# A change to a kernel

A Trainium2 kernel in raw Bass. Each change is traced through the code before it is run; then its result is given, and at the end why.

## The inputs

From the reference program:

~~~python
kernel_name = 'mk_xattn_seq_d2_seqx_r2_ca45b9'
~~~

The reference program's inputs, by name, type and shape:

~~~text
x: float32 [8, 512, 512]
ctx_1024: float32 [8, 512, 512]
L0_xattn_Wq: float32 [512, 512]
L0_xattn_Wk: float32 [512, 512]
L0_xattn_Wv: float32 [512, 512]
L1_xattn_gq: float32 [512]
L1_xattn_bq: float32 [512]
L1_xattn_gkv: float32 [512]
L1_xattn_bkv: float32 [512]
L1_xattn_Wq: float32 [512, 512]
L1_xattn_Wkv: float32 [512, 1024]
L1_xattn_Wproj: float32 [512, 512]
L1_xattn_bproj: float32 [512]
L1_xattn_gm: float32 [512]
L1_xattn_bm: float32 [512]
L1_xattn_W1: float32 [512, 2048]
L1_xattn_b1: float32 [2048]
L1_xattn_W2: float32 [2048, 512]
L1_xattn_b2: float32 [512]
~~~

## The kernel

This version passes the check below. Parts that the changes do not touch are left out, as marked.

~~~python
import numpy as np
import concourse.bass as bass
from concourse import mybir
F32 = mybir.dt.float32
F32R = mybir.dt.float32r
ACT = mybir.ActivationFunctionType
ALU = mybir.AluOpType
AX = mybir.AxisListType
P = 128
T = 512
D = 512
F = 2048
B = 8
NH = 16
DK = D // NH
FC = D // P
TC = T // P
HC = F // P
G = P // DK
SCALE = float(DK) ** -0.5
EPS = 1e-5
KQ = 3 * DK
KM = KQ + 1
VW = 2 * DK + 1
CH = NH * TC
NP = B + 1
STACK_DMAS = 4
PLACE_DMAS = 2
# ... lines 29 to 38 stand in the diff
    return 1 if kind in COST else 4
class Plan:
    def __init__(self):
        self.ticks = 0
        self.s_at, self.t_at, self.pv_at = {}, {}, {}
        self.fill = {}
        self.tick_of_s, self.tick_of_pv = {}, {}
        self.bursts = {}
        self.units, self.no, self.ends, self.hi_no = [], {}, {}, {}
        self.his = 0
        self.build()
    def unit_number(self, u):
        if u not in self.no:
            self.no[u] = len(self.units)
            self.units.append(u)
            if u[0] in ("a", "k", "q", "v", "ht"):
                self.hi_no[u] = self.his
                self.his += 1
        return self.no[u]
    def spread(self, ticks, units, front=False, behind=False):
        todo = [(u, i, COST.get(u[0], 12.0) / parts_of(u[0])) for u in units for i in range(parts_of(u[0]))]
        places = [(t, p) for t in ticks for p in ((0,) if front else (2,) if behind else (0, 1, 2))]
        total, done, at = sum(x[2] for x in todo), 0.0, 0
        for u, i, cost in todo:
            self.unit_number(u)
            at = min(len(places) - 1, int((done + cost / 2) * len(places) / total))
            t, p = places[at]
            self.fill.setdefault((t, p), []).append((*u, i))
            done += cost
            if i == parts_of(u[0]) - 1:
                self.ends[u] = (t, p)
    def core(self, first, last, tick):
        for s in range(first, last):
            at = tick + s - first
            self.s_at[at], self.t_at[at + SHIFT], self.pv_at[at + WEIGH] = s, s, s
            self.tick_of_s[s], self.tick_of_pv[s] = at, at + WEIGH
    def build(self):
        spread = self.spread
        for t, units in enumerate(([("a", 0, c) for c in range(FC)], [("a", 1, c) for c in range(FC)],
                                   [("k", 0, 0)], [("q", 0, 0)], [("v", 0, 0), ("v", 0, 1)],
                                   [("v", 0, 2), ("v", 0, 3)])):
            spread([t], units, front=True)
        t0 = PRE
        self.core(0, CH, t0)
        spread(range(t0, t0 + 9), [(kind, 0, g) for g in range(1, G) for kind in "kq"])
        def keys_values(b):
            units = []
            for c in range(4):
                units += [("k", b + 1, c), ("v", b + 1, c)]
                if b + 1 < B:
                    units.append(("a", 3 + b, c))
            return units
        early = [("a", 2, c) for c in range(FC)]
        for b in range(6):
            early += keys_values(b)
        drained = t0 + CH + WEIGH
        spread(range(t0 + 9, drained), early)
        late = keys_values(6) + keys_values(7)
        gap = drained
        spread([gap], [("tg", 0, g) for g in range(G - 1)] + late[:5], front=True)
        spread([gap + 1], [("tg", 0, G - 1)] + late[5:7], front=True)
        spread([gap + 2], late[7:9], front=True)
        spread([gap + 3], late[9:12], front=True)
        spread([gap + 4], [("a", 10, c) for c in range(FC)], front=True)
        spread([gap + 5], late[12:13], front=True)
        spread([gap + 6], [("q", 1, 0)], front=True)
        spread([gap + 7], late[13:15], front=True)
        self.gap = gap
        self.base = {n: gap + 8 + (n - 1) * CH for n in range(1, NP + 1)}
        self.core(CH, NP * CH, self.base[1])
        queries = [("q", 1, g) for g in range(1, G)] + late[15:] + [("a", 11, c) for c in range(FC)]
        for n in range(2, NP):
            for g in range(G):
                queries.append(("q", n, g))
# ... lines 113 to 119 stand in the diff
            return [("hid", n, 4 * group + c) for c in range(4)]
        def burst(tick, n, group, units):
            self.bursts.setdefault(tick, []).append((n, group))
            spread([tick], units, front=True)
        for n in range(2, NP + 1):
            at, old, new = base[n], n - 2, n - 1
            tail = n == NP
            outs = [("out", new, t) for t in range(TC)]
# ... lines 128 to 135 stand in the diff
                spread([drain + 3], turns, front=True)
                spread([drain + 4], hidden(new, 0), front=True)
                burst(drain + 5, new, 0, hidden(new, 1))
                burst(drain + 6, new, 1, second(new, 0))
                spread([drain + 7], hidden(new, 2), front=True)
                burst(drain + 8, new, 2, second(new, 1))
                spread([drain + 9], hidden(new, 3), front=True)
                burst(drain + 10, new, 3, second(new, 2))
                spread([drain + 11], second(new, 3), front=True)
# ... lines 145 to 164 stand in the diff
NO = PLAN.no
TICKS = PLAN.ticks
def listed(pairs):
    out = {}
    for t, x in pairs:
        out.setdefault(t, []).append(x)
    return out
EVACUATED = {}
for _u in PLAN.units:
    _t, _p = PLAN.ends[_u]
    EVACUATED.setdefault((_t + (_p == 2), _p == 1), []).append(_u)
NORMS = [("y", b) for b in range(B)] + [("x", b) for b in range(B)] + [("h", n) for n in range(1, NP)]
NORM_NO = {u: i for i, u in enumerate(NORMS)}
# ... lines 178 to 183 stand in the diff
    return ("a", 2 + b if kind == "y" else 10 + b, FC - 1)
def ready(*u):
    return NO[u] + 1
def emptied(*u):
# ... lines 188 to 202 stand in the diff
    return tuple(at), at[-1], (at[-1],) * 4
def norm_tables():
    stats, deviations, scales = [], [], []
    for u in NORMS:
        a, b, c = norm_ticks(*u)
        stats += [(at, (*u, t)) for t, at in enumerate(a)]
        deviations.append((b, u))
# ... lines 210 to 218 stand in the diff
    return g == G - 1 and n in (0, NP - 1)
INVERTS, JOINS = [], []
for _n in range(NP):
    for _g in range(G):
        _at = group_tick(_n, _g)
        if is_last_group(_n, _g):
            INVERTS += [(_at + 1, (_n, _g, s)) for s in range(4)]
            JOINS += [(_at + 1, (_n, _g, s)) for s in range(4)]
        elif _g == G - 1:
# ... lines 228 to 232 left out
INVERTS, JOINS = listed(INVERTS), listed(JOINS)
WHOLE = ["wk", "wv", "wq"]
WHOLE_LOAD = {"wk": 0, "wv": PRE + 3, "wq": PRE + 11}
WHOLE_HI = listed([(PRE + 1, "wk"), (PRE + 5, "wv"), (PRE + 14, "wq")])
WHOLE_LO = listed([(PRE + 1 + c // 2, ("wk", c)) for c in range(FC)] + [(PRE + 5 + c // 2, ("wv", c))
                  for c in range(FC)] + [(PRE + 14 + c // 2, ("wq", c)) for c in range(FC)])
PIECES = 16
# ... lines 240 to 246 stand in the diff
B2_SUMS = listed([(norm_ticks("h", n)[2][0] + 1, n) for n in range(1, NP)])
def sync_tables():
    heads, rows, places, values, stores, stage, first, second, res, outs = ([] for _ in range(10))
    for h in range(NP * NH):
        at = PLAN.tick_of_s[h * TC]
        n, g = h // NH, h % NH // G
        stored = max(PLAN.end("k", n, g), PLAN.end("q", n, g)) + 1
        heads.append((max(at - STACK_AHEAD, stored), h))
        rows.append((at + TC, h))
        at = PLAN.tick_of_pv[h * TC + TC - 1]
        places.append((at + (4 if h % G == 0 else 1), h))
    for n in range(NP):
        for g in range(G):
            at = PLAN.tick_of_pv[n * CH + g * G * TC] - 12
            values.append((max(at, max(PLAN.end("v", n, c) for c in range(TC)) + 1), (n, g)))
    for u in PLAN.units:
        if u[0] in ("k", "q", "v"):
            stores.append((PLAN.end(*u) + 1, u))
# ... lines 265 to 271 stand in the diff
            freed = PLAN.end("hid", before // HC + 1, before % HC) + 1 if before >= 0 else PLAN.base[1] + 56
            first.append((max(freed, PLAN.base[n + 1] - 8), (n, c)))
        for group in range(4):
            before = n * 4 + group - 1 - 4
# ... lines 276 to 282 stand in the diff
        else:
            outs += [(PLAN.end("y2", n, 12 + t) + 1, (n, t)) for t in range(TC)]
    return [listed(x) for x in (heads, rows, places, values, stores, stage, first, second, res, outs)]
HEADS, ROWS, PLACES, VALUES, STORES, STAGE_LOADS, W1_LOADS, W2_LOADS, RES_LOADS, OUT_STORES = sync_tables()
def by_vector(j):
    h, c = divmod(j, TC)
    return (TC - 1) * h + (c if c >= POOL_CHUNK else c + 1)
def xattn_program(nc, x, ctx, l0wq, l0wk, l0wv, wq, wk, wv, wo, w1, w2, cols, bproj, b2, ident, out):
    def scratch(name, shape):
        return nc.dram_tensor(name, shape, F32, kind="Internal").ap()
    kd = scratch("k_scratch", (NP, D, 2, T))
    qd = scratch("q_scratch", (NP, D, 2, T))
    vd = scratch("v_scratch", (NP, G, P, TC, G * VW))
    w1d = scratch("w1_scratch", (HC, P, FC * 2 * P))
    w2d = scratch("w2_scratch", (HC, P, 2 * D))
    place = [-(-nc.sbuf_base // 64) * 64]
    def sb(name, shape, dt, at=None):
# ... lines 300 to 324 left out
    mv = sb("mv", [P, 2, TC, 2], F32)
    var_e = sb("var_e", [P, TC], F32)
    rstd = sb("rstd", [P, 2, TC], F32)
    m_mean = sb("m_mean", [P, TC], F32)
    shift = sb("shift", [P, 2, TC], F32)
# ... lines 330 to 334 left out
    wo_s = sb("wo_s", [P, 2, FC, D], F32R)
    oT_at = place[0]
    oT = sb("oT", [P, 2, FC, T], F32R)
# ... lines 338 to 343 left out
    ht = sb("ht", [P, TC, D], F32)
    hT_at = place[0]
    hT = sb("hT", [P, 2, FC, T], F32R)
    g_at = place[0]
    g_s = sb("g_s", [P, 2, 2, 4, T], F32R)
    h_at = place[0]
    h_st = sb("h_st", [P, 2, 4, T], F32)
    w1_at = place[0]
    w1_r = sb("w1_r", [P, 4, FC, 2, P], F32R)
# ... lines 353 to 355 left out
    xres = [xres_a, xres_b]
    l0wk_s = sb("l0wk_s", [P, 2, FC, D], F32R, at=wo_at)
    l0wv_s = sb("l0wv_s", [P, 2, FC, D], F32R, at=oT_at)
    l0wq_s = sb("l0wq_s", [P, 2, FC, D], F32R, at=hT_at)
    wq_s = sb("wq_s", [P, 2, FC, D], F32R, at=hT_at)
    wk_s = sb("wk_s", [P, 2, FC, D], F32R, at=w1_at)
    wv_s = sb("wv_s", [P, 2, FC, D], F32R, at=w2_at)
    l0wk_raw = sb("l0wk_raw", [P, FC, D], F32, at=tgt2_at)
    l0wq_raw = sb("l0wq_raw", [P, FC, D], F32, at=p_at)
    l0wv_raw = sb("l0wv_raw", [P, FC, D], F32, at=p_at + 4 * TC * T)
    whole_raw = sb("whole_raw", [P, FC, D], F32, at=tgt2_at)
# ... lines 367 to 371 left out
    xt0 = sb("xt0", [P, TC, D], F32, at=ht_at)
    wo_raw = sb("wo_raw", [P, FC, D], F32, at=ht_at)
    aT = sb("aT", [P, 2, 2, FC, T], F32R, at=g_at)
    stage = sb("stage", [P, 2, TC, D], F32, at=h_at)
    def col(k, c):
        return col_s[:, FC * k + c:FC * k + c + 1]
    ps_s = nc.alloc_psum_tensor("ps_s", [P, 2, T], F32)
    ps_t = nc.alloc_psum_tensor("ps_t", [P, 2, T], F32)
    ps_o = nc.alloc_psum_tensor("ps_o", [P, 2, T], F32)
# ... lines 381 to 383 left out
    sem = nc.alloc_semaphore
# ... lines 385 to 400 left out
    wo_split = sem("wo_split")
    unit_ready = sem("unit_ready")
# ... lines 403 to 424 left out
    join_own = sem("join_own")
    o_joined = sem("o_joined")
    x_summed = sem("x_summed")
    x0_summed = sem("x0_summed")
    ln_var = sem("ln_var")
    ln_eps = sem("ln_eps")
    ln_rstd = sem("ln_rstd")
# ... lines 432 to 439 stand in the diff
    b2_summed = sem("b2_summed")
# ... lines 441 to 446 stand in the diff
        return dram[b].rearrange("(c p) d -> p c d", p=P)
    def staged_src(kind, b):
        return rows(ctx if kind == "y" else x, b)
    whole_dram = {"wk": wk, "wv": wv, "wq": wq}
    whole_s = {"wk": wk_s, "wv": wv_s, "wq": wq_s}
    def piece_view(i, a):
        if i < PIECES // 2:
            return piece_out[:, i % 2].rearrange("p c (k a j) -> p c k a j", k=FC, a=2)[:, :, :, a]
        return piece_out[:, i % 2].rearrange("p c (a j) -> p c a j", a=2)[:, :, a]
    def piece_in(i):
# ... lines 457 to 462 stand in the diff
    def _(sp):
        def load_stack(h):
            n, g, k = h // NH, h % NH // G, h % G
            own = slice(h % NH * DK, h % NH * DK + DK)
            if h >= G:
                sp.wait_ge(t_ready, (h - G) * TC + TC)
# ... lines 469 to 473 left out
            for dst, src in ((q_st[0:2 * DK, k], qd[n, own]), (k_st[0:2 * DK, k], k_hi),
                             (q_st[2 * DK:KQ, k], qd[n, own, 0]), (k_st[2 * DK:KQ, k], kd[n, own, 1])):
                sp.dma_start(dst.bitcast(F32), src).then_inc(stack_loaded[k], 16)
# ... lines 477 to 481 left out
        def place_head(h):
            j, done = h % G, h // G
            q = slice(j * DK, j * DK + DK)
            sp.wait_ge(o_moved, h + 1)
            if done:
                sp.wait_ge(o_joined, done)
# ... lines 488 to 501 left out
        def store(kind, n, i):
            sp.wait_ge(evacuated, ready(kind, n, i))
# ... lines 504 to 512 left out
        def load_stage(kind, b):
            i = STAGE_NO[kind, b]
            if i >= 2:
                sp.wait_ge(unit_ready, ready(*transposed(*STAGED[i - 2])))
            sp.dma_start(stage[:, i % 2], staged_src(kind, b)).then_inc(stage_loaded[i % 2], 16)
# ... lines 518 to 524 left out
        def load_piece(i):
# ... lines 526 to 529 left out
            src = w1 if i < PIECES // 2 else w2
            c = 2 * (i % (PIECES // 2))
            sp.dma_start(piece_raw[:, i % 2], src[c:c + 2].rearrange("c p e -> p c e"))\
                .then_inc(piece_loaded[i % 2], 16)
        def store_piece(i):
            sp.wait_ge(piece_split, i + 1)
            dst = w1d if i < PIECES // 2 else w2d
            c = 2 * (i % (PIECES // 2))
            sp.dma_start(dst[c:c + 2].rearrange("c p e -> p c e"), piece_out[:, i % 2].bitcast(F32))\
                .then_inc(piece_stored[i % 2], 16)
        def load_residual(n):
            if n >= 3:
                sp.wait_ge(out_stored[n % 2], 16 * ((n - 1) // 2))
            elif n == 1:
                for s in range(2):
                    sp.wait_ge(v_stored[s], 16 * (NP * TC // 2))
            else:
                for s in range(2):
                    sp.wait_ge(kq_stored[s], 16 * (NP * G))
            sp.dma_start(xres[n % 2][:], rows(x, n - 1)).then_inc(res_loaded[n % 2], 16)
        def store_out(n, t):
            if t < 0:
                sp.wait_ge(evacuated, ready("y2", n, 15))
                sp.dma_start(rows(out, n - 1), xres[n % 2][:]).then_inc(out_stored[n % 2], 16)
            else:
                sp.wait_ge(evacuated, ready("y2", n, 12 + t))
                sp.dma_start(rows(out, n - 1)[:, t], xres[n % 2][:, t]).then_inc(out_stored[n % 2], 16)
# ... lines 557 to 559 left out
        sp.dma_start(xt0[:], rows(x, 0)).then_inc(x0_loaded, 16)
# ... lines 561 to 565 left out
        for tick in range(TICKS):
            for h in ROWS.get(tick, []):
                load_row(h)
            for u in STORES.get(tick, []):
                store(*u)
            for h in HEADS.get(tick, []):
                load_stack(h)
            for h in PLACES.get(tick, []):
                place_head(h)
            for n, g in VALUES.get(tick, []):
                load_values(n, g)
            for n in RES_LOADS.get(tick, []):
                load_residual(n)
            for n, t in OUT_STORES.get(tick, []):
                store_out(n, t)
            for kind, b in STAGE_LOADS.get(tick, []):
                load_stage(kind, b)
            if tick == PRE:
# ... lines 584 to 592 left out
            if tick == WO_AT - 4:
                sp.wait_ge(unit_ready, ready("a", 10, FC - 1))
                sp.dma_start(wo_raw[:], wo).then_inc(wo_loaded, 16)
        last = NP - 1
# ... lines 597 to 599 left out
    def _(pe):
        def transposes(u, src):
            for t in range(TC):
                ins = nc.tensor.transpose(bank(u)[:, t * P:t * P + P], src(t), id_s[:])
            ins.then_inc(unit_ready, 1)
        def part(kind, n, c, i):
# ... lines 606 to 608 left out
            if kind == "a":
                if n in (1, 10):
                    src = xt0
                else:
                    src = stage[:, (STAGE_NO["y", max(0, n - 2)] if n < 10 else STAGE_NO["x", n - 10]) % 2]
                if c == 0:
                    if n == 0:
                        pe.wait_ge(stage_loaded[0], 16)
# ... lines 617 to 627 stand in the diff
                pe.wait_ge(o_joined, c + 1)
                transposes(u, lambda t: o_l0[:, c, t * P:t * P + P])
# ... lines 630 to 636 stand in the diff
                act = (1 if kind == "q" else 0) if n == 0 else (9 if kind == "q" else 1) + n
                if c == 0:
                    pe.wait_ge(evacuated, ready("a", act, i))
                src = aT[:, act % 2]
                if n == 0:
                    w = {"k": l0wk_s, "q": l0wq_s, "v": l0wv_s}[kind]
                    if i == 0 and c == 0:
# ... lines 644 to 648 left out
                if kind == "v":
                    lhs, rhs = [src[:, a, i, c * P:c * P + P] for a in range(2)], [w[:, b, i] for b in range(2)]
                else:
                    lhs, rhs = [w[:, a, i, c * P:c * P + P] for a in range(2)], [src[:, b, i] for b in range(2)]
            elif kind == "out":
                if c == 0 and i == 0:
                    pe.wait_ge(o_joined, (n + 1) * G)
                    if n == 1:
                        pe.wait_ge(wo_split, 1)
                lhs, rhs = [oT[:, a, i, c * P:c * P + P] for a in range(2)], [wo_s[:, b, i] for b in range(2)]
            elif kind == "hid":
# ... lines 660 to 662 left out
                if c == 0:
                    pe.wait_ge(evacuated, ready("ht", n, i))
                lhs, rhs = [w1_r[:, j % 4, i, a] for a in range(2)], [hT[:, b, i] for b in range(2)]
            else:
                group, t = divmod(c, TC)
                done = GELU_NO[n, group]
                if t == 0:
                    if i == 0:
                        pe.wait_ge(g_split, done + 1)
                    pe.wait_ge(w2_loaded[i], 16 * ((n - 1) * 4 + group + 1))
                lhs = [g_s[:, done % 2, a, i, t * P:t * P + P] for a in range(2)]
                rhs = [w2_r[:, i, b] for b in range(2)]
            for m, (a, b) in enumerate(((0, 0), (0, 1), (1, 0))):
                ins = nc.tensor.matmul(bank(u), lhs[a], rhs[b], start=(i == 0 and m == 0), stop=(i == 3 and m == 2))
            if i == 3:
                ins.then_inc(unit_ready, 1)
        def fill(tick, at):
            for kind, n, c, i in PLAN.fill.get((tick, at), []):
                part(kind, n, c, i)
        pe.wait_ge(ident_loaded, 16)
        for tick in range(TICKS):
            s = PLAN.s_at.get(tick)
# ... lines 685 to 693 left out
            s = PLAN.t_at.get(tick)
# ... lines 695 to 708 left out
            s = PLAN.pv_at.get(tick)
            if s is not None:
                h, c = divmod(s, TC)
                group = h // G
                if c == 0:
                    if h >= 2:
                        pe.wait_ge(o_moved, h - 1)
                    if h % G == 0:
                        pe.wait_ge(v_loaded[group % 2], 16 * (group // 2 + 1))
# ... lines 718 to 721 left out
                for m, src in enumerate((p_hi, p_lo)):
                    ins = nc.tensor.matmul(ps_o[0:VW, h % 2], v_s[:, group % 2, c, h % G], src[:, c],
                                           start=(c == 0 and m == 0), stop=(c == TC - 1 and m == 1))
                ins.then_inc(pv_done, 1)
            fill(tick, 2)
    @block.scalar
    def _(act):
        def plain(u, dst, src):
            act.wait_ge(unit_ready, NO[u] + 1)
            act.activation(dst, src, ACT.Identity).then_inc(hi_ready, 1)
        def affine(u, dst, gain, bias, c):
            act.wait_ge(unit_ready, NO[u] + 1)
            act.activation(dst, bank(u), ACT.Identity, bias=col(bias, c), scale=col(gain, c))
            act.activation(bank(u), bank(u), ACT.Identity, bias=col(bias, c), scale=col(gain, c))\
                .then_inc(hi_ready, 1)
        def evacuate(kind, n, c):
            u = (kind, n, c)
            if kind == "a":
                dst = aT[:, n % 2, 0, c]
                if n < 2:
                    plain(u, dst, bank(u))
                else:
                    if n == 2 and c == 0:
                        act.wait_ge(const_loaded, 48)
                    affine(u, dst, *((GKV, BKV) if n < 10 else (GQ, BQ)), c)
            elif kind == "ht":
                affine(u, hT[:, 0, c], GM, BM, c)
            elif kind in ("k", "q"):
# ... lines 750 to 753 left out
            elif kind == "v":
# ... lines 755 to 758 left out
        def load_w1(n, c):
            i = (n - 1) * HC + c
            if i >= 4:
                act.wait_ge(unit_ready, ready("hid", (i - 4) // HC + 1, (i - 4) % HC))
            elif i == 0:
                act.wait_ge(unit_ready, ready("k", NP - 1, G - 1))
# ... lines 765 to 767 left out
                .then_inc(w1_loaded[i % 4], 16)
        def load_w2(n, group, c):
            i = (n - 1) * 4 + group
            if c == 0:
                if i:
                    act.wait_ge(unit_ready, ready("y2", (i - 1) // 4 + 1, (i - 1) % 4 * 4 + 3))
                else:
# ... lines 775 to 791 stand in the diff
        for tick in range(TICKS):
            for u in EVACUATED.get((tick, False), []):
                evacuate(*u)
# ... lines 795 to 801 stand in the diff
                c = s % TC
                act.wait_ge(t_ready, s + 1)
                if s >= TC:
                    act.wait_ge(pv_done, s + 1 - TC)
                if s == 0:
                    act.wait_ge(l0_split, 3)
                act.activation(p_hi[:, c], ps_t[:, c % 2], ACT.Exp, scale=SCALE)
                whole = ps_t[:, c % 2]
                if c == POOL_CHUNK:
                    whole = p_full[:]
                    if s >= TC:
                        act.wait_ge(p_pool_split, s // TC)
# ... lines 814 to 819 stand in the diff
                act.wait_ge(pv_done, s + 1)
                if h >= 2:
                    act.wait_ge(o_placed[(h - 2) % G], ((h - 2) // G + 1) * (16 * PLACE_DMAS))
                act.activation(o_raw[0:VW, h % 2], ps_o[0:VW, h % 2], ACT.Identity).then_inc(o_moved, 1)
            for n, c in W1_LOADS.get(tick, []):
# ... lines 825 to 833 stand in the diff
                l0_weights("l0wq", l0wq_s, l0wq_raw)
            if tick == 2:
                l0_weights("l0wv", l0wv_s, l0wv_raw)
            for name in WHOLE_HI.get(tick, []):
                if name == "wq":
                    act.wait_ge(unit_ready, ready("q", 0, G - 1))
                act.wait_ge(whole_loaded, 16 * (WHOLE.index(name) + 1))
                act.activation(whole_s[name][:, 0], whole_raw[:], ACT.Identity).then_inc(whole_hi, 1)
    @block.vector
    def _(dve):
        def low(u, dst, hi, view=lambda b: b):
            dve.wait_ge(hi_ready, PLAN.hi_no[u] + 1)
            dve.tensor_tensor(dst, view(bank(u)), hi.bitcast(F32), ALU.subtract).then_inc(evacuated, 1)
        def evacuate(kind, n, c):
# ... lines 848 to 850 left out
            elif kind == "ht":
                low(u, hT[:, 1, c], hT[:, 0, c])
            elif kind in ("k", "q"):
                j = KQ_NO[u] % 2
                low(u, kq_out[:, j, 1], kq_out[:, j, 0])
            elif kind == "v":
# ... lines 857 to 859 left out
            elif kind == "tg":
                dve.wait_ge(unit_ready, NO[u] + 1)
# ... lines 862 to 865 left out
            elif kind == "out":
                if c == 0:
                    dve.wait_ge(res_summed, n)
                dve.wait_ge(unit_ready, NO[u] + 1)
                dve.tensor_tensor(xres[n % 2][:, c], bank(u), xres[n % 2][:, c], ALU.add).then_inc(evacuated, 1)
            elif kind == "hid":
                done = GELU_NO[n, c // 4]
                if c % 4 == 0 and done >= 2:
                    dve.wait_ge(g_split, done - 1)
                dve.wait_ge(unit_ready, NO[u] + 1)
                dve.tensor_scalar(h_st[:, done % 2, c % 4], bank(u), col_s[:, 6 * FC + c:6 * FC + c + 1], None,
                                  ALU.add).then_inc(evacuated, 1)
            else:
                if c < TC:
                    dve.wait_ge(b2_summed, n)
# ... lines 881 to 890 stand in the diff
                dve.wait_ge(evacuated, ready("out", i, t))
            elif t == 0:
                if kind == "y":
                    dve.wait_ge(stage_loaded[STAGE_NO[kind, i] % 2], 16 * (STAGE_NO[kind, i] // 2 + 1))
                elif i:
                    dve.wait_ge(x_summed, i)
                else:
                    for r in range(TC):
                        dve.tensor_tensor(xt0[:, r], xt0[:, r], tgt2[:, r], ALU.add).then_inc(x0_summed, 1)
                    dve.wait_ge(x0_summed, TC)
            dve.bn_stats(stats[:, t], src[:, t])
            if t < TC - 1:
# ... lines 903 to 920 stand in the diff
                for j in range(G):
                    dve.wait_ge(o_placed[j], (done + 1) * (16 * PLACE_DMAS))
                dve.transpose(rs_t[:], rs[:]).then_inc(inv_own, 1)
            elif step == 1:
                dve.wait_ge(inv_own, done * 2 + 1)
                sums = rs_t[:].rearrange("p (b e) -> p b e", e=DK)[:, :, 0]
                dve.reciprocal(rinv[:], sums).then_inc(inv_own, 1)
            elif step == 2:
                dve.wait_ge(inv_own, done * 2 + 2)
                dve.tensor_copy(rs_t[:].rearrange("p (b e) -> p b e", e=DK),
                                rinv[:].unsqueeze(2).broadcast_to([P, T // DK, DK])).then_inc(inv_copied, 1)
            else:
                dve.wait_ge(inv_copied, done + 1)
                dve.transpose(rs[:], rs_t[:]).then_inc(inv_ready, 1)
        def l0_weights(name, order, dst, raw):
            dve.wait_ge(l0_hi, order)
            dve.tensor_tensor(dst[:, 1], raw[:], dst[:, 0].bitcast(F32), ALU.subtract).then_inc(l0_split, 1)
        dve.memset(k_st[KQ:KM].bitcast(F32), 1.0).then_inc(consts_set, 1)
        dve.memset(rs[:], 1.0).then_inc(consts_set, 1)
        dve.memset(rs_t[:], 1.0).then_inc(consts_set, 1)
        dve.memset(v_out[:, :, :, 2 * DK:VW].bitcast(F32), 1.0).then_inc(consts_set, 1)
# ... lines 942 to 950 stand in the diff
                dve.wait_ge(s_ready, s + 1)
                dve.tensor_reduce(negmax[:, h % 2, c:c + 1], ps_s[:, c % 2], AX.X, ALU.max,
                                  negate=True).then_inc(s_maxed, 1)
                if c == TC - 1:
                    dve.wait_ge(s_maxed, s + 1)
                    if h >= 2:
                        dve.wait_ge(row_loaded[h % 2], 16 * ROW_DMAS * (h // 2))
                    dve.transpose(negmax_t[:, h % 2], negmax[:, h % 2].bitcast(F32)).then_inc(max_turned, 1)
            for u in EVACUATED.get((tick, False), []):
                evacuate(*u)
            s = PLAN.t_at.get(tick)
            if s is not None and s % TC != POOL_CHUNK:
                c = s % TC
                dve.wait_ge(p_exp, s + 1)
                dve.tensor_tensor(p_lo[:, c], ps_t[:, c % 2], p_hi[:, c].bitcast(F32),
                                  ALU.subtract).then_inc(p_split, 1)
            for u in EVACUATED.get((tick, True), []):
                evacuate(*u)
            for n, g, step in INVERTS.get(tick, []):
# ... lines 970 to 976 left out
            for kind, i, t in STATS.get(tick, []):
                statistics(kind, i, t)
    @block.gpsimd
    def _(pool):
        def whole_low(name, c):
# ... lines 982 to 984 left out
            ins = pool.tensor_tensor(w[:, 1, c], whole_raw[:, c], w[:, 0, c].bitcast(F32), ALU.subtract)
            if c == FC - 1:
                ins.then_inc(whole_split, 1)
        def piece(i):
            if i == 0:
                pool.wait_ge(unit_ready, ready("k", 0, G - 1))
# ... lines 991 to 995 left out
            pool.tensor_tensor(piece_view(i, 1), piece_in(i), piece_view(i, 0).bitcast(F32), ALU.subtract)\
                .then_inc(piece_split, 1)
        def split_wo():
            pool.wait_ge(wo_loaded, 16)
            for s in range(2):
                pool.wait_ge(piece_stored[s], 16 * (PIECES // 2))
            pool.tensor_copy(wo_s[:, 0], wo_raw[:]).then_inc(wo_hi, 1)
            pool.wait_ge(wo_hi, 1)
            pool.tensor_tensor(wo_s[:, 1], wo_raw[:], wo_s[:, 0].bitcast(F32), ALU.subtract).then_inc(wo_split, 1)
# ... lines 1005 to 1034 stand in the diff
                for j in range(G):
                    pool.wait_ge(o_placed[j], (done + 1) * (16 * PLACE_DMAS))
                pool.tensor_tensor(o_a, o_a, o_b, ALU.add).then_inc(join_own, 1)
            elif step == 1:
                pool.wait_ge(join_own, done * 3 + 1)
                pool.wait_ge(inv_ready, done + 1)
                if n == 0:
                    if g == 0:
                        pool.wait_ge(unit_ready, ready("v", 0, TC - 1))
                    pool.tensor_tensor(o_l0[:, g], o_a, rs[:], ALU.mult).then_inc(o_joined, 1)
                    pool.sem_inc(join_own, 2)
                    return
                if g == 0:
                    pool.wait_ge(unit_ready, ready("tg", 0, G - 1) if n == 1 else ready("out", n - 1, TC - 1))
                pool.tensor_tensor(oT[:, 0, g], o_a, rs[:], ALU.mult).then_inc(join_own, 1)
            elif step == 2 and n:
                pool.tensor_tensor(o_a, o_a, rs[:], ALU.mult).then_inc(join_own, 1)
            elif step == 3 and n:
                pool.wait_ge(join_own, done * 3 + 3)
                pool.tensor_tensor(oT[:, 1, g], o_a, oT[:, 0, g].bitcast(F32), ALU.subtract).then_inc(o_joined, 1)
# ... lines 1055 to 1057 left out
        for tick in range(TICKS):
            s = PLAN.t_at.get(tick)
            if s is not None and s % TC == POOL_CHUNK:
                if s == POOL_CHUNK:
                    pool.wait_ge(l0_split, 3)
                pool.wait_ge(p_exp, s + 1)
                pool.tensor_tensor(p_lo[:, POOL_CHUNK], p_full[:], p_hi[:, POOL_CHUNK].bitcast(F32),
                                   ALU.subtract).then_inc(p_pool_split, 1)
            for n, g, step in JOINS.get(tick, []):
# ... lines 1067 to 1080 stand in the diff
                piece(i)
            for b, t in X_SUMS.get(tick, []):
                i = STAGE_NO["x", b]
                buf = stage[:, i % 2]
                if t == 0:
                    pool.wait_ge(stage_loaded[i % 2], 16 * (i // 2 + 1))
                    if b == 1:
                        pool.wait_ge(evacuated, ready("tg", 0, G - 1))
                ins = pool.tensor_tensor(buf[:, t], buf[:, t], tgt2[:, t], ALU.add)
                if t == TC - 1:
                    ins.then_inc(x_summed, 1)
# ... lines 1092 to 1094 left out
                pool.tensor_tensor(tgt2[:], tgt2[:], bp_s[:].unsqueeze(1).broadcast_to([P, TC, D]), ALU.add)\
                    .then_inc(bias_added, 1)
            for n, t in RES_SUMS.get(tick, []):
                if t == 0:
                    pool.wait_ge(res_loaded[n % 2], 16 * ((n + 1) // 2))
                    pool.wait_ge(bias_added, 1)
                ins = pool.tensor_tensor(xres[n % 2][:, t], xres[n % 2][:, t], tgt2[:, t], ALU.add)
# ... lines 1102 to 1108 stand in the diff
                split_wo()
    block_cm.__exit__(None, None, None)
def kernel(x, ctx_1024, L0_xattn_Wq, L0_xattn_Wk, L0_xattn_Wv, L1_xattn_gq, L1_xattn_bq, L1_xattn_gkv,
           L1_xattn_bkv, L1_xattn_Wq, L1_xattn_Wkv, L1_xattn_Wproj, L1_xattn_bproj, L1_xattn_gm,
           L1_xattn_bm, L1_xattn_W1, L1_xattn_b1, L1_xattn_W2, L1_xattn_b2):
    import concourse.bacc as bacc
    from concourse.bass_utils import run_bass_kernel_spmd
# ... lines 1116 to 1121 left out
    w1 = np.asarray(L1_xattn_W1).reshape(FC, P, HC, P).transpose(2, 1, 0, 3).reshape(HC, P, FC * P)
# ... lines 1123 to 1144 left out
    out = nc.dram_tensor("out", (B, T, D), F32, kind="ExternalOutput").ap()
# ... lines 1146 to 1148 left out
~~~

## The check

Each version is built for the chip and then run in the instruction-level simulator with its race detector on. The run must end, and the outputs must be finite and agree with the reference within bounds. A version can fail by a data race, a semaphore race, a deadlock, NaN or inf, wrong values, a read of memory that it has not written, or a refusal by the build. The simulator fills memory that was never written with NaN and refuses most reads of bytes that still belong to an earlier tile. The race detector takes semaphore waits and drains, with what follows from them, as order. Queue order serves between TensorE's matmuls and transposes, except in the row-tile case below; on another engine it does not order a compute instruction's write after an earlier compute instruction's read, whatever the distance. It also counts as data races, when nothing orders them, two engines on one PSUM bank and 32-partition quadrant, reads included; two matmuls from different row tiles of one tiling mode into one bank and quadrant; and two Pool instructions in which different Q7 cores both read or both write the same 16 partitions, the cores being counted from each operand's start partition. A wait on an engine's compute instruction covers its earlier compute instructions. Most reads of SBUF or PSUM bytes last written under another tensor's name are refused, padding included.

## Change 1, to the kernel above

~~~diff
--- before.py
+++ after.py
@@ -29,10 +29,10 @@
 ROW_DMAS = TC
 NCOLS = 6 * FC + HC
 GQ, BQ, GKV, BKV, GM, BM = range(6)
-SHIFT = 8
-WEIGH = 10
+SHIFT = 7
+WEIGH = 9
 POOL_CHUNK = 2
-STACK_AHEAD = 4
+STACK_AHEAD = 5
 PRE = 6
 COST = {"a": 2.0, "tg": 2.0, "ht": 2.0}
 def parts_of(kind):
@@ -113,7 +113,7 @@
                 if n + 1 < NP:
                     queries.append(("a", 10 + n, g))
         base = self.base
-        spread(range(base[1], base[2] + 16), queries)
+        spread(range(base[1], base[2] + 14), queries[:-2])
         def second(n, group):
             return [("y2", n, 4 * group + t) for t in range(TC)]
         def hidden(n, group):
@@ -128,8 +128,8 @@
             turns = [("ht", new, c) for c in range(FC)]
             if tail:
                 drain = at + WEIGH
-                burst(at + 6, old, 2, second(old, 1))
-                spread([at + 7], hidden(old, 3), behind=True)
+                burst(at + 5, old, 2, second(old, 1))
+                spread([at + 6], hidden(old, 3), behind=True)
                 burst(drain, old, 3, second(old, 2))
                 spread([drain + 1], outs, front=True)
                 spread([drain + 2], second(old, 3), front=True)
@@ -145,20 +145,21 @@
                 self.ticks = drain + 13
                 continue
             if old:
-                burst(at + 6, old, 2, second(old, 1)[:3])
-                spread(range(at + 7, at + 16), second(old, 1)[3:] + hidden(old, 3)[:3])
-                spread(range(at + 16, at + 26), outs + hidden(old, 3)[3:])
-                burst(at + 27, old, 3, second(old, 2)[:3])
-                spread(range(at + 28, at + 42), second(old, 2)[3:] + turns + hidden(new, 0))
-                burst(at + 42, new, 0, second(old, 3)[:3])
-                spread(range(at + 43, at + 56), second(old, 3)[3:] + hidden(new, 1))
+                burst(at + 5, old, 2, second(old, 1)[:2])
+                spread(range(at + 6, at + 14), second(old, 1)[2:] + hidden(old, 3)[:2])
+                spread(range(at + 14, at + 23), outs + hidden(old, 3)[2:])
+                burst(at + 23, old, 3, second(old, 2)[:2])
+                rest = second(old, 2)[2:]
+                spread(range(at + 24, at + 42), turns[:1] + rest[:1] + turns[1:2] + rest[1:] + turns[2:] + hidden(new, 0))
+                burst(at + 42, new, 0, second(old, 3)[:2])
+                spread(range(at + 43, at + 56), second(old, 3)[2:] + hidden(new, 1))
             else:
-                spread(range(at + 16, at + 26), outs)
-                spread(range(at + 28, at + 42), turns + hidden(new, 0))
+                spread(range(at + 14, at + 23), outs[:1] + queries[-2:-1] + outs[1:3] + queries[-1:] + outs[3:])
+                spread(range(at + 25, at + 42), turns + hidden(new, 0))
                 burst(at + 42, new, 0, [])
                 spread(range(at + 43, at + 56), hidden(new, 1))
-            burst(at + 56, new, 1, second(new, 0)[:3])
-            spread(range(at + 57, at + CH + 6), second(new, 0)[3:] + hidden(new, 2))
+            burst(at + 56, new, 1, second(new, 0)[:2])
+            spread(range(at + 57, at + CH + 5), second(new, 0)[2:] + hidden(new, 2))
     def end(self, *u):
         return self.ends[u][0]
 PLAN = Plan()
@@ -178,6 +179,8 @@
 KQ_NO = {u: i for i, u in enumerate(u for u in PLAN.units if u[0] in ("k", "q"))}
 V_NO = {u: i for i, u in enumerate(u for u in PLAN.units if u[0] == "v")}
 GELU_NO = {u: i for i, u in enumerate(u for t in sorted(PLAN.bursts) for u in PLAN.bursts[t])}
+G_HALVES = listed([(t + (1 + c if t < PLAN.base[NP] + WEIGH else 0), (n, group, c))
+                   for t in sorted(PLAN.bursts) for n, group in PLAN.bursts[t] for c in range(4)])
 STAGED = [("y", b) for b in range(B)] + [("x", b) for b in range(1, B)]
 STAGE_NO = {u: i for i, u in enumerate(STAGED)}
 def transposed(kind, b):
@@ -188,15 +191,12 @@
     t, p = PLAN.ends[u]
     return t + (p == 2)
 def norm_ticks(kind, i):
-    if kind == "y":
-        at = PRE + 1 if i == 0 else PLAN.end("a", 2 + i, 0) - 7
+    if kind == "y" or i and kind == "x":
+        at = PRE + 1 if (kind, i) == ("y", 0) else PLAN.end("a", (2 if kind == "y" else 10) + i, 0) - 6
         return (at, at, at + 1, at + 1), at + 2, (at + 3, at + 3, at + 4, at + 4)
     if kind == "x":
-        if i == 0:
-            at = PLAN.gap + 2
-            return (at,) * 4, at, (at + 1,) * 4
-        at = PLAN.end("a", 10 + i, 0) - 7
-        return (at, at, at + 1, at + 1), at + 2, (at + 3, at + 3, at + 4, at + 4)
+        at = PLAN.gap + 2
+        return (at,) * 4, at, (at + 1,) * 4
     at = [emptied("out", i, t) for t in range(TC)]
     if i < NP - 1:
         at = [t + 1 for t in at]
@@ -210,9 +210,6 @@
         scales += [(at, (*u, t)) for t, at in enumerate(c)]
     return listed(stats), listed(deviations), listed(scales)
 STATS, DEVIATIONS, SCALES = norm_tables()
-POOL_NO = {u: i for i, u in enumerate(u for u in NORMS if u[0] != "h" and u != ("x", 0))}
-def scaled_by(kind, i):
-    return "scalar" if kind == "h" else "vector" if (kind, i) == ("x", 0) else "gpsimd"
 def group_tick(n, g):
     return PLAN.tick_of_pv[n * CH + (g + 1) * G * TC - 1]
 def is_last_group(n, g):
@@ -240,7 +237,7 @@
 def piece_tick(i):
     return PRE + 19 + (i * 5) // 2
 PIECE_SPLIT = listed([(piece_tick(i), i) for i in range(PIECES)])
-X_SUMS = listed([(norm_ticks("x", b)[0][0] - 2 + t // 2, (b, t)) for b in range(1, B) for t in range(TC)])
+X_SUMS = listed([(norm_ticks("x", b)[0][0] - 4 + t, (b, t)) for b in range(1, B) for t in range(TC)])
 RES_SUMS = listed([(PLAN.base[n + 1] + (10 if n == 1 else 3) + t, (n, t)) for n in range(1, NP) for t in range(TC)])
 BIAS_AT = PLAN.base[2] + 8
 WO_AT = PLAN.base[1] + 30
@@ -265,7 +262,7 @@
     for kind, b in STAGED[2:]:
         i = STAGE_NO[kind, b]
         freed = PLAN.end(*transposed(*STAGED[i - 2])) + 1
-        stage.append((max(freed, norm_ticks(kind, b)[0][0] - 8), (kind, b)))
+        stage.append((max(freed, norm_ticks(kind, b)[0][0] - (4 if kind == "y" else 9)), (kind, b)))
     for n in range(1, NP):
         for c in range(HC):
             before = n * HC + c - 4 - HC
@@ -276,7 +273,7 @@
             at = PLAN.base[2] + 30
             if before >= 0:
                 at = PLAN.end("y2", before // 4 + 1, before % 4 * 4 + 3) + 1
-            second += [(at + (3 * c if at < PLAN.base[NP] else 0), (n, group, c)) for c in range(4)]
+            second += [(at + (2 * c if at < PLAN.base[NP] else 0), (n, group, c)) for c in range(4)]
         res.append((PLAN.base[n + 1], n))
         if n < NP - 1:
             outs.append((PLAN.end("y2", n, 15) + 1, (n, -1)))
@@ -432,8 +429,6 @@
     ln_minus = sem("ln_minus")
     ln_shift = sem("ln_shift")
     normed = sem("normed")
-    x0_normed = sem("x0_normed")
-    h_normed = sem("h_normed")
     res_loaded = [sem(f"res_loaded_{i}") for i in range(2)]
     bias_added = sem("bias_added")
     res_summed = sem("res_summed")
@@ -441,6 +436,7 @@
     w1_loaded = [sem(f"w1_loaded_{i}") for i in range(4)]
     w2_loaded = [sem(f"w2_loaded_{i}") for i in range(4)]
     gelu_done = sem("gelu_done")
+    g_hi = sem("g_hi")
     g_split = sem("g_split")
     out_stored = [sem(f"out_stored_{i}") for i in range(2)]
     def rows(dram, b):
@@ -457,6 +453,10 @@
         if i < PIECES // 2:
             return piece_raw[:, i % 2].rearrange("p c (k j) -> p c k j", k=FC)
         return piece_raw[:, i % 2]
+    def source(kind, i):
+        if kind == "h":
+            return xres[i % 2]
+        return xt0 if (kind, i) == ("x", 0) else stage[:, STAGE_NO[kind, i] % 2]
     block_cm = nc.Block()
     block = block_cm.__enter__()
     @block.sync
@@ -617,11 +617,7 @@
                     elif n == 1:
                         pe.wait_ge(x0_loaded, 16)
                     else:
-                        u_in = ("y", n - 2) if n < 10 else ("x", n - 10)
-                        if n == 10:
-                            pe.wait_ge(x0_normed, 1)
-                        else:
-                            pe.wait_ge(normed, POOL_NO[u_in] + 1)
+                        pe.wait_ge(normed, NORM_NO["y" if n < 10 else "x", (n - 2) % B] + 1)
                 transposes(u, lambda t: src[:, t, c * P:c * P + P])
                 return
             if kind == "tg":
@@ -630,7 +626,7 @@
                 return
             if kind == "ht":
                 if c == 0:
-                    pe.wait_ge(h_normed, n)
+                    pe.wait_ge(normed, NORM_NO["h", n] + 1)
                 transposes(u, lambda t: ht[:, t, c * P:c * P + P])
                 return
             if kind in ("k", "q", "v"):
@@ -775,17 +771,21 @@
                     act.wait_ge(unit_ready, ready("v", NP - 1, TC - 1))
             act.dma_start(w2_r[:, c].rearrange("p a j -> p (a j)").bitcast(F32), w2d[group * 4 + c])\
                 .then_inc(w2_loaded[c], 16)
-        def scale_result(n):
-            no = NORM_NO["h", n]
-            act.wait_ge(ln_shift, n)
-            if n == 1:
-                act.wait_ge(wo_split, 1)
-            else:
-                act.wait_ge(unit_ready, ready("ht", n - 1, FC - 1))
-            for t in range(TC):
-                ins = act.activation(ht[:, t], xres[n % 2][:, t], ACT.Identity, bias=shift[:, no % 2, t:t + 1],
-                                     scale=rstd[:, no % 2, t:t + 1])
-            ins.then_inc(h_normed, 1)
+        def scaled(kind, i, t):
+            no = NORM_NO[kind, i]
+            if t == 0:
+                act.wait_ge(ln_shift, no + 1)
+                if (kind, i) == ("y", 0):
+                    act.wait_ge(unit_ready, ready("a", 0, FC - 1))
+                elif kind == "h" and i == 1:
+                    act.wait_ge(wo_split, 1)
+                elif kind == "h":
+                    act.wait_ge(unit_ready, ready("ht", i - 1, FC - 1))
+            src, dst = (xres[i % 2], ht) if kind == "h" else (source(kind, i),) * 2
+            ins = act.activation(dst[:, t], src[:, t], ACT.Identity, bias=shift[:, no % 2, t:t + 1],
+                                 scale=rstd[:, no % 2, t:t + 1])
+            if t == TC - 1:
+                ins.then_inc(normed, 1)
         def l0_weights(name, dst, raw):
             act.wait_ge(l0_loaded[name], 16)
             act.activation(dst[:, 0], raw[:], ACT.Identity).then_inc(l0_hi, 1)
@@ -795,7 +795,6 @@
             for n, group in PLAN.bursts.get(tick, []):
                 done = GELU_NO[n, group]
                 act.wait_ge(evacuated, ready("hid", n, 4 * group + 3))
-                act.activation(g_s[:, done % 2, 0], h_st[:, done % 2], ACT.Gelu)
                 act.activation(h_st[:, done % 2], h_st[:, done % 2], ACT.Gelu).then_inc(gelu_done, 1)
             s = PLAN.t_at.get(tick)
             if s is not None:
@@ -814,6 +813,11 @@
                 act.activation(whole, ps_t[:, c % 2], ACT.Exp, scale=SCALE).then_inc(p_exp, 1)
             for u in EVACUATED.get((tick, True), []):
                 evacuate(*u)
+            for n, group, c in G_HALVES.get(tick, []):
+                done = GELU_NO[n, group]
+                if c == 0:
+                    act.wait_ge(gelu_done, done + 1)
+                act.activation(g_s[:, done % 2, 0, c], h_st[:, done % 2, c], ACT.Identity).then_inc(g_hi, 1)
             s = PLAN.pv_at.get(tick)
             if s is not None and s % TC == TC - 1:
                 h = s // TC
@@ -825,9 +829,8 @@
                 load_w1(n, c)
             for n, group, c in W2_LOADS.get(tick, []):
                 load_w2(n, group, c)
-            for kind, n, t in SCALES.get(tick, []):
-                if scaled_by(kind, n) == "scalar" and t == 0:
-                    scale_result(n)
+            for kind, i, t in SCALES.get(tick, []):
+                scaled(kind, i, t)
             if tick == 0:
                 l0_weights("l0wk", l0wk_s, l0wk_raw)
             if tick == 1:
@@ -881,10 +884,6 @@
                 dve.wait_ge(unit_ready, NO[u] + 1)
                 t = c % TC
                 dve.tensor_tensor(xres[n % 2][:, t], bank(u), xres[n % 2][:, t], ALU.add).then_inc(evacuated, 1)
-        def source(kind, i):
-            if kind == "h":
-                return xres[i % 2]
-            return xt0 if (kind, i) == ("x", 0) else stage[:, STAGE_NO[kind, i] % 2]
         def statistics(kind, i, t):
             src, no = source(kind, i), NORM_NO[kind, i]
             if kind == "h":
@@ -903,18 +902,10 @@
                 return
             dve.drain()
             if no >= 2:
-                dve.wait_ge(ln_shift if kind == "h" and i >= 3 else ln_rstd, i - 2 if kind == "h" and i >= 3 else no - 1)
+                dve.wait_ge(ln_shift, no - 1)
             for r in range(TC):
                 ins = dve.bn_aggr(mv[:, no % 2, r], stats[:, r])
             ins.then_inc(ln_var, 1)
-        def scale_x0(t):
-            no = NORM_NO["x", 0]
-            if t == 0:
-                dve.wait_ge(ln_rstd, no + 1)
-            ins = dve.tensor_scalar(xt0[:, t], xt0[:, t], mv[:, no % 2, t, 0:1], rstd[:, no % 2, t:t + 1],
-                                    ALU.subtract, ALU.mult)
-            if t == TC - 1:
-                ins.then_inc(x0_normed, 1)
         def invert(n, g, step):
             done = n * G + g
             if step == 0:
@@ -942,9 +933,6 @@
         dve.memset(negmax[:].bitcast(F32), 0.0)
         dve.drain()
         for tick in range(TICKS):
-            for kind, i, t in SCALES.get(tick, []):
-                if scaled_by(kind, i) == "vector":
-                    scale_x0(t)
             s = PLAN.s_at.get(tick)
             if s is not None:
                 h, c = divmod(s, TC)
@@ -1005,30 +993,17 @@
         def inverse_deviation(kind, i):
             no = NORM_NO[kind, i]
             pool.wait_ge(ln_var, no + 1)
+            if no >= 2:
+                pool.wait_ge(normed, no - 1)
             if no:
-                pool.wait_ge(ln_rstd, no)
-            if kind == "h" and i >= 3:
-                pool.wait_ge(h_normed, i - 2)
+                pool.wait_ge(ln_shift, no)
             pool.tensor_tensor(var_e[:], mv[:, no % 2, :, 1], eps_s[:], ALU.add).then_inc(ln_eps, 1)
-            if kind == "h":
-                pool.tensor_scalar(m_mean[:], mv[:, no % 2, :, 0], -1.0, None, ALU.mult).then_inc(ln_minus, 1)
+            pool.tensor_scalar(m_mean[:], mv[:, no % 2, :, 0], -1.0, None, ALU.mult).then_inc(ln_minus, 1)
             pool.wait_ge(ln_eps, no + 1)
             pool.tensor_tensor(rstd[:, no % 2], var_e[:], m_half[:], ALU.pow).then_inc(ln_rstd, 1)
-            if kind == "h":
-                pool.wait_ge(ln_minus, i)
-                pool.wait_ge(ln_rstd, no + 1)
-                pool.tensor_tensor(shift[:, no % 2], m_mean[:], rstd[:, no % 2], ALU.mult).then_inc(ln_shift, 1)
-        def scale_staged(kind, i, t):
-            no = NORM_NO[kind, i]
-            buf = stage[:, STAGE_NO[kind, i] % 2, t]
-            if t == 0:
-                pool.wait_ge(ln_rstd, no + 1)
-                if (kind, i) == ("y", 0):
-                    pool.wait_ge(unit_ready, ready("a", 0, FC - 1))
-            ins = pool.tensor_scalar(buf, buf, mv[:, no % 2, t, 0:1], rstd[:, no % 2, t:t + 1],
-                                     ALU.subtract, ALU.mult)
-            if t == TC - 1:
-                ins.then_inc(normed, 1)
+            pool.wait_ge(ln_minus, no + 1)
+            pool.wait_ge(ln_rstd, no + 1)
+            pool.tensor_tensor(shift[:, no % 2], m_mean[:], rstd[:, no % 2], ALU.mult).then_inc(ln_shift, 1)
         def join(n, g, step):
             done = n * G + g
             if step == 0:
@@ -1067,14 +1042,13 @@
                 join(n, g, step)
             for kind, i in DEVIATIONS.get(tick, []):
                 inverse_deviation(kind, i)
-            for kind, i, t in SCALES.get(tick, []):
-                if scaled_by(kind, i) == "gpsimd":
-                    scale_staged(kind, i, t)
-            for n, group in PLAN.bursts.get(tick, []):
+            for n, group, c in G_HALVES.get(tick, []):
                 done = GELU_NO[n, group]
-                pool.wait_ge(gelu_done, done + 1)
-                pool.tensor_tensor(g_s[:, done % 2, 1], h_st[:, done % 2], g_s[:, done % 2, 0].bitcast(F32),
-                                   ALU.subtract).then_inc(g_split, 1)
+                pool.wait_ge(g_hi, 4 * done + c + 1)
+                ins = pool.tensor_tensor(g_s[:, done % 2, 1, c], h_st[:, done % 2, c],
+                                         g_s[:, done % 2, 0, c].bitcast(F32), ALU.subtract)
+                if c == 3:
+                    ins.then_inc(g_split, 1)
             for name, c in WHOLE_LO.get(tick, []):
                 whole_low(name, c)
             for i in PIECE_SPLIT.get(tick, []):
@@ -1102,7 +1076,7 @@
                 if t == TC - 1:
                     ins.then_inc(res_summed, 1)
             for n in B2_SUMS.get(tick, []):
-                pool.wait_ge(h_normed, n)
+                pool.wait_ge(normed, NORM_NO["h", n] + 1)
                 pool.tensor_tensor(xres[n % 2][:], xres[n % 2][:], b2_s[:].unsqueeze(1).broadcast_to([P, TC, D]),
                                    ALU.add).then_inc(b2_summed, 1)
             if tick == WO_AT:
~~~

### Trace

1. The hunks, in order.
 - Constants: SHIFT 8→7, WEIGH 10→9, STACK_AHEAD 4→5.
 - Queries: spread to `base[2] + 14`, with the last two units moved among the "out" units at n=2.
 - Tail: the burst of group 2 moves to `at + 5` and hidden group 3 to `at + 6`. The steady state's bursts and spreads shift too.
 - `G_HALVES` is new: four ticks of rounding per burst in the steady state, the burst's own tick in the tail.
 - `norm_ticks`: y and x share a lead of 6. `POOL_NO` and `scaled_by` go.
 - `X_SUMS`, stage loads and W2 loads are retimed.
 - Semaphores: `x0_normed` and `h_normed` go, `g_hi` comes, `normed` counts all norms. `source` moves outward.
 - ScalarE: `scaled` handles every norm, Gelu runs once in place, and rounding goes to `g_s[..., 0, c]`.
 - VectorE: `scale_x0` goes and the `bn_aggr` wait changes.
 - Pool: shift is computed for every norm, and the low half of g is taken per c.

2. Stack loads. Head h waits `t_ready` for head h-4. Its last transposed step is at s_at(h)-16+3+7 = s_at(h)-6, and the load is issued at s_at(h)-5. The tick order holds.

3. Query tail. `queries` ends with q(8,0..3), since the "a" append needs n+1 < 9. So `queries[-2:-1]` is q(8,2) and `queries[-1:]` is q(8,3), each placed once. Numbers follow issue order: the first spread stops at base[2]+13, and outs with the two queries start at base[2]+14. `unit_ready` and `hi_ready` counts stay in order.

4. Norm numbering. `normed` waits use NORM_NO+1. For n=2 that is y0 → 1, for n=10 (10-2)%8=0 → x0 → 9, for n=17 x7 → 16. h1 is 17. Do the norms run in that order? y7 scales near gap-3, x0 at gap+3, x1 near base[1]+13, x7 near base[2]+1, and h1 only after the outs from base[2]+14. They do.

5. Norm buffers. `mv[no % 2]` is rewritten after `dve.wait_ge(ln_shift, no - 1)`, which covers both Pool reads by norm no-2. ScalarE no longer reads mv. Slots of `rstd` and `shift` are rewritten after `pool.wait_ge(normed, no - 1)`, which covers ScalarE's reads for no-2. The single `var_e` and `m_mean` are rewritten after `pool.wait_ge(ln_shift, no)`, whose increment follows both reads.

6. In-place scaling. ScalarE overwrites stage or xt0 after `ln_shift`. That follows `ln_var`, and the `bn_stats` reads are before `dve.drain()`. For y0 the raw transposes are covered by `ready("a", 0, FC - 1)`. For h the waits on `wo_split` and on the previous ht transposes came along from `scale_result`.

7. Stage loads for x. Units cost 464 over 78 ticks, about 5.95 per tick, so four q and four a take about 9.4 ticks. With X the end of a(10+b,0), the slot frees near X-11 and the sums start at X-10. Could the load fall a tick after the sum? Even then Pool waits on a unit whose PE work needs Pool results from earlier ticks, so no cycle shows here.

8. Gelu, steady state. ScalarE does `h_st = Gelu(h_st)` and increments `gelu_done`. The rounding waits `gelu_done, done + 1`, and Pool waits `g_hi, 4 * done + c + 1`. For done=0, c=0..3 the values are 1..4, matching ScalarE's order. `g_split` rises on c=3 only and covers the earlier three. A burst at at+23 is rounded at at+24..27, and its second-layer units come at at+42. The lead is ample.

9. Gelu, tail. Let at = base[9], so drain = at+9. The burst (7,2) is at at+5. Since at+5 < base[NP]+WEIGH = at+9, its halves land at at+5+1+c: at+6, at+7, at+8 and at+9. Thus c=3 falls in tick drain. Who needs it? `burst(drain, old, 3, second(old, 2))` puts y2(7,8..11) at (drain, 0), and PE begins the first with `pe.wait_ge(g_split, done + 1)` for group 2. So PE in tick drain waits for Pool's c=3 subtraction in tick drain.

10. What precedes that subtraction on Pool? Pool's tick runs the split of p, then `JOINS`, then `DEVIATIONS`, then `G_HALVES`. The last s is 575 at base[9]-1, and its pv tick is base[9]-1+9 = base[9]+8. `is_last_group(8, 3)` is true, so `JOINS += [(_at + 1, ...)]` puts all four join steps in tick base[9]+9 = drain, and INVERTS likewise. Join step 1 does `pool.wait_ge(inv_ready, done + 1)` with done = 8*4+3 = 35, so Pool needs the 36th inversion.

11. What precedes that inversion on VectorE? Its tick runs `EVACUATED.get((tick, False))` first and INVERTS after both evacuations. The units y2(7,8..11) end at (drain, 0), so their key is (drain, False). VectorE evacuates them in the `else` branch after `dve.wait_ge(unit_ready, NO[u] + 1)`.

12. The cycle is closed. VectorE waits in the y2 evacuation for PE. PE waits `g_split` for Pool's c=3. Pool waits `inv_ready` in the join. The inversion sits behind the y2 evacuation on VectorE. Can another order break it? Every engine has a fixed instruction stream here; the Trainium skill states strict FIFO for VectorE and GpSimd, and MATMULs in program order on TensorE. Only c=3 increments `g_split`, and only step 3 of `invert` increments `inv_ready`. In the earlier code Pool subtracted the whole burst at at+6, before the join's tick, so `g_split` was already up.

13. Does ScalarE alter this? In tick drain its rounding of (7,2,3) follows the Gelu of (7,3), which waits for hid(7,15), finished in tick at+6. So `g_hi` arrives, but Pool never reaches its wait on it. Lines left out near the INVERTS loop are not needed for the cycle.

14. Ranking. The norm rewrite, query move and retimed loads close on printed waits. The tail cycle is certain on every schedule and is met at tick drain, after base[9]. No race found comes earlier. The expected failure is that the run stops there, with PE, VectorE and Pool waiting on each other.

Verdict before the run: it deadlocks (chance of passing: 4 in 100).

### Result

The version deadlocked.

~~~text
DeadlockException: Deadlock detected!
simulate(): machine quiescent with 17 timeline(s) still parked — deadlock:
  core 0 I-12675: parked on SemWait { wait: SyncWait { sync_type: semaphore, id: 180, ant_name: Some("g_split"), wait_mode: sem_ge_imm, wait_value: Some(27), wait_reg: None }, receive_overhead_ns: 12 }
  core 0 I-17505: parked on SemWait { wait: SyncWait { sync_type: semaphore, id: 122, ant_name: Some("unit_ready"), wait_mode: sem_ge_imm, wait_value: Some(460), wait_reg: None }, receive_overhead_ns: 4 }
  core 0 I-21695: parked on SemWait { wait: SyncWait { sync_type: semaphore, id: 122, ant_name: Some("unit_ready"), wait_mode: sem_ge_imm, wait_value: Some(457), wait_reg: None }, receive_overhead_ns: 7 }
  core 0 I-23153: parked on SemWait { wait: SyncWait { sync_type: semaphore, id: 154, ant_name: Some("inv_ready"), wait_mode: sem_ge_imm, wait_value: Some(36), wait_reg: None }, receive_overhead_ns: 35 }
[cut]
~~~

## Trying a fix

Steps 9 to 12 found this cycle: `g_split` at 27 is burst (7, 2) plus one, `unit_ready` at 457 is the evacuation behind it, and `inv_ready` at 36 is Pool's join. The repair must finish all halves before tick drain, as the tail branch does.

~~~diff
--- before.py
+++ after.py
@@ -180,5 +180,5 @@
 V_NO = {u: i for i, u in enumerate(u for u in PLAN.units if u[0] == "v")}
 GELU_NO = {u: i for i, u in enumerate(u for t in sorted(PLAN.bursts) for u in PLAN.bursts[t])}
-G_HALVES = listed([(t + (1 + c if t < PLAN.base[NP] + WEIGH else 0), (n, group, c))
+G_HALVES = listed([(t + (1 + c if t < PLAN.base[NP] else 0), (n, group, c))
                    for t in sorted(PLAN.bursts) for n, group in PLAN.bursts[t] for c in range(4)])
 STAGED = [("y", b) for b in range(B)] + [("x", b) for b in range(1, B)]
~~~

All four halves of (7, 2) now fall in tick base[9]+5, after its Gelu and four ticks before the join, so `g_split` reaches 27 without the last inversion. The order of the halves and all counts stay the same. Steady bursts, the last at base[8]+56, keep their offsets. The waits reported lie in the tail, so earlier ticks were passed; what remains is a fault in the later tail or in values, which seems unlikely. Chance of passing: 88 in 100.

The patched version passed the check.

The run confirms that the patched version ends with values in bounds; it was not run on a chip. The patch cures the fault and gives up only the spreading of (7, 2) over four ticks. The sentence before the patch, "finish all halves before tick drain", is too wide: those of (7, 3) still fall in `drain`, and of (7, 2) only the last, c=3, had to move. Running `G_HALVES` before `JOINS` on Pool would also break the cycle, untested.

## Why change 1 failed

A subtraction that raises `g_split` must not stand on Pool behind a join whose inversion VectorE reaches only after evacuating the units which wait for that `g_split`. The rule comes from the code's instruction order; the Trainium skill adds strict FIFO on VectorE and program-order MATMULs.

In the earlier kernel Pool subtracted the whole of group (7, 2) in its burst's tick, before `drain`. A chip would hang as well (not run).

The trace in hindsight. The forecast was right, and steps 9 to 12 decided it. Step 1 is false in one place: it puts the tail's halves in the burst's own tick, but the test `t < PLAN.base[NP] + WEIGH` spreads those of (7,2), as step 9 finds. Step 5's "no longer" is loose: in the printed earlier code Pool and VectorE read `mv` for scaling, and ScalarE did not. Step 3's placing of the queries holds. Step 7 estimated the stage-load tick and left a late load open; the patched version keeps those lines, and it passed, so the check settles that doubt. The left-out lines around `INVERTS` were not needed. The trace named no second fault, and the run showed none.

To carry over. When work is spread over later ticks, recompute the tick of the piece that raises the semaphore at the pipeline's tail, and check within that tick what each in-order engine must finish before it.
